# A change to a kernel

A Trainium2 kernel in Tile for eight cores. Each change is traced through the code before it is run; then its result is given, and at the end why.

## The inputs

From the reference program:

~~~python
kernel_name = 'mk_prb_d1_jaxref_r4_309c20'
def setup_float32(seed: int=0):
    np.random.seed(seed)
    _w = jnp.asarray
    def _L0_attn_setup():
        import jax, jax.numpy as jnp
        import numpy as np
        B, T, C = (8, 256, 512)
        def wkv(time_decay, time_first, k, v):
            w = -jnp.exp(time_decay)
            u = time_first
            b, t, c = k.shape
            k_t = jnp.transpose(k, (1, 0, 2))
            v_t = jnp.transpose(v, (1, 0, 2))
            def step(carry, kv):
                p, q, o = carry
                kt, vt = kv
                no = jnp.maximum(o, u + kt)
                A = jnp.exp(o - no)
                Bc = jnp.exp(u + kt - no)
                y = (A * p + Bc * vt) / (A * q + Bc)
                no2 = jnp.maximum(w + o, kt)
                A2 = jnp.exp(w + o - no2)
                B2 = jnp.exp(kt - no2)
                return ((A2 * p + B2 * vt, A2 * q + B2, no2), y)
            init = (jnp.zeros((b, c), k.dtype), jnp.zeros((b, c), k.dtype), jnp.full((b, c), -1e+38, k.dtype))
            _, y = jax.lax.scan(step, init, (k_t, v_t))
            return jnp.transpose(y, (1, 0, 2))
        key = jax.random.key(0)
        k1, k2, k3, k4, k5 = jax.random.split(key, 5)
        x = jax.random.normal(k1, (B, T, C), dtype=jnp.float32)
        W_rvk = jax.random.normal(k2, (3 * C, C), dtype=jnp.float32) / np.sqrt(C).astype(np.float32)
        W_out = jax.random.normal(k3, (C, C), dtype=jnp.float32) / np.sqrt(C).astype(np.float32)
        time_decay = jax.random.normal(k4, (C,), dtype=jnp.float32) * 0.1
        time_first = jax.random.normal(k5, (C,), dtype=jnp.float32) * 0.1
        return {'x': x, 'W_rvk': W_rvk, 'W_out': W_out, 'time_decay': time_decay, 'time_first': time_first}
    _L0_attn_in = _L0_attn_setup()
    def _L0_ffn_setup():
        import jax, jax.numpy as jnp
        import numpy as np
        B, S, H = (2, 512, 512)
        INTER = 256
        N_ROUTED = 8
        ZERO = 4
        TOTAL = N_ROUTED + ZERO
        TOP_K = 2
        SCALE = 1.5
        key = jax.random.key(0)
        k0, k1, k2, k3, k4, k5 = jax.random.split(key, 6)
        w = 0.02
        return {'hidden_states': jax.random.normal(k0, (B, S, H), jnp.float32), 'classifier_w': jax.random.normal(k1, (TOTAL, H), jnp.float32) * w, 'e_score_correction_bias': jax.random.normal(k2, (TOTAL,), jnp.float32) * w, 'gate_w': jax.random.normal(k3, (N_ROUTED, INTER, H), jnp.float32) * w, 'up_w': jax.random.normal(k4, (N_ROUTED, INTER, H), jnp.float32) * w, 'down_w': jax.random.normal(k5, (N_ROUTED, H, INTER), jnp.float32) * w}
    _L0_ffn_in = _L0_ffn_setup()
    _d = {'L0_attn_x': _L0_attn_in['x'], 'L0_attn_W_rvk': _L0_attn_in['W_rvk'], 'L0_attn_W_out': _L0_attn_in['W_out'], 'L0_attn_time_decay': _L0_attn_in['time_decay'], 'L0_attn_time_first': _L0_attn_in['time_first'], 'L0_ffn_classifier_w': _L0_ffn_in['classifier_w'], 'L0_ffn_e_score_correction_bias': _L0_ffn_in['e_score_correction_bias'], 'L0_ffn_gate_w': _L0_ffn_in['gate_w'], 'L0_ffn_up_w': _L0_ffn_in['up_w'], 'L0_ffn_down_w': _L0_ffn_in['down_w']}
    _x0 = _d['L0_attn_x']
    _d['L0_attn_x'] = jax.random.normal(jax.random.fold_in(jax.random.key(0), 1), (1, 2048, 512), dtype=_x0.dtype)
    del _x0
    return _d
def setup_inputs():
    return {k: jnp.asarray(v).astype(jnp.bfloat16) for k, v in setup_float32(0).items()}
~~~

## The kernel

This version passes the check below.

~~~python
from concourse import mybir
import concourse.bass as bass
from concourse.masks import make_identity
AX = ("core_a", "core_b", "hbm")
ACT = mybir.ActivationFunctionType
ALU = mybir.AluOpType
ENG = mybir.EngineType
X = mybir.AxisListType.X
BF = mybir.dt.bfloat16
F32 = mybir.dt.float32
NEG = -1e38
T = 256
NE = 8
def input_shard_spec():
    return {"L0_attn_x": (None, AX, None)}
def kernel(tc, ins, outs):
    nc = tc.nc
    with (
        tc.sbuf_pool(name="c", bufs=1) as cp,
        tc.sbuf_pool(name="wk", bufs=3) as wk,
        tc.psum_pool(name="po", bufs=1) as po,
        tc.psum_pool(name="pg", bufs=2) as pg,
        tc.psum_pool(name="pm", bufs=2) as pm,
    ):
        with tc.manual_schedule(engines={ENG.PE, ENG.Activation, ENG.DVE}):
            body(tc, nc, ins, outs, cp, wk, po, pg, pm)
def body(tc, nc, ins, outs, cp, wk, po, pg, pm):
    V, S, G, PE = nc.vector, nc.scalar, nc.gpsimd, nc.tensor
    out = outs[0]
    x = ins["L0_attn_x"]
    w_rvk, w_out = ins["L0_attn_W_rvk"], ins["L0_attn_W_out"]
    gw, uw, dw = ins["L0_ffn_gate_w"], ins["L0_ffn_up_w"], ins["L0_ffn_down_w"]
    cw, eb = ins["L0_ffn_classifier_w"], ins["L0_ffn_e_score_correction_bias"]
    td, tf = ins["L0_attn_time_decay"], ins["L0_attn_time_first"]
    xr = x[0].rearrange("(a p) d -> p a d", p=128)
    xs = [cp.tile([128, 512], BF, name=f"xs{a}") for a in range(2)]
    nc.sync.dma_start(out=xs[0][:], in_=xr[:, 0, :])
    S.dma_start(out=xs[1][:], in_=xr[:, 1, :])
    small = cp.tile([12, 512], BF, name="small")
    tdf = cp.tile([8, 128], BF, name="tdf")
    S.dma_start(out=tdf[0:4, :], in_=td[:].rearrange("(a p) -> a p", p=128))
    S.dma_start(out=tdf[4:8, :], in_=tf[:].rearrange("(a p) -> a p", p=128))
    S.dma_start(out=small[:], in_=cw[:, :])
    ebb = cp.tile([128, 12], BF, name="ebb")
    S.dma_start(out=ebb[:], in_=eb[:].unsqueeze(0).to_broadcast([128, 12]))
    S.preload_act_table(ACT.Exp)
    wpr = [cp.tile([128, 4, 512], BF, name=f"wpr{i}") for i in range(3)]
    wo = cp.tile([128, 4, 512], BF, name="wo")
    for i in (2, 1, 0):
        nc.sync.dma_start_transpose(wpr[i][:], w_rvk[i * 512 : (i + 1) * 512, :])
    gt = [cp.tile([128, 4, 512], BF, name=f"gt{e}") for e in range(NE // 2)]
    ut = [cp.tile([128, 4, 512], BF, name=f"ut{e}") for e in range(NE // 2)]
    dt_ = [cp.tile([128, 2, 1024], BF, name=f"dt{e}") for e in range(NE // 2)]
    def load_g(e):
        nc.sync.dma_start_transpose(gt[e][:], gw[2 * e : 2 * e + 2].rearrange("e i h -> (e i) h"))
    def load_u(e):
        nc.sync.dma_start_transpose(ut[e][:], uw[2 * e : 2 * e + 2].rearrange("e i h -> (e i) h"))
    def load_d(e):
        nc.sync.dma_start_transpose(dt_[e][:], dw[2 * e : 2 * e + 2].rearrange("e h i -> (e h) i"))
    load_g(0)
    load_u(0)
    load_d(0)
    ident = cp.tile([128, 128], BF, name="ident")
    junk = cp.tile([128, 512], BF, name="junk")
    V.memset(junk[:], 1.0)
    make_identity(nc, ident[:])
    eps = cp.tile([128, 2], F32, name="eps")
    G.memset(eps[:], -0.5)
    revt = cp.tile([128, T], F32, name="revt")
    G.iota(revt[:], pattern=[[-1, T]], base=T - 1, channel_multiplier=0, allow_small_or_imprecise_dtypes=True)
    fwdt = cp.tile([128, T], F32, name="fwdt")
    G.iota(fwdt[:], pattern=[[1, T]], base=0, channel_multiplier=0, allow_small_or_imprecise_dtypes=True)
    iota12 = cp.tile([128, 12], F32, name="iota12")
    G.iota(iota12[:], pattern=[[1, 12]], base=0, channel_multiplier=0, allow_small_or_imprecise_dtypes=True)
    for i in range(9):
        pj = pm.tile([128, 512], F32, name="pt")
        PE.matmul(pj[:], junk[:, 0:128], junk[:], start=True, stop=True)
    st = cp.tile([128, 2, 6], F32, name="st")
    mv = [cp.tile([128, 2], F32, name=f"mv{a}") for a in range(2)]
    rstd = [cp.tile([128, 1], F32, name=f"rstd{a}") for a in range(2)]
    vare = [cp.tile([128, 1], F32, name=f"vare{a}") for a in range(2)]
    xn = [cp.tile([128, 512], BF, name=f"xn{a}") for a in range(2)]
    for a in range(2):
        V.bn_stats(out=st[:, a, :], in_=xs[a][:])
        V.bn_aggr(out=mv[a][:], in_=st[:, a, :])
        V.tensor_scalar_add(vare[a][:], mv[a][:, 1:2], 1e-5)
        G.tensor_tensor(out=rstd[a][:], in0=vare[a][:], in1=eps[:, 0:1], op=ALU.pow)
    pt = pm.tile([128, 4, 256], BF, name="pt")
    PE.transpose(pt[:, 0, 16:24], tdf[0:8, :], ident[0:8, 0:8])
    for c in range(4):
        PE.transpose(pt[:, c, 0:12], small[0:12, c * 128 : (c + 1) * 128], ident[0:12, 0:12])
    tdt = cp.tile([128, 8], F32, name="tdt")
    cwt = cp.tile([128, 4, 12], BF, name="cwt")
    V.tensor_copy(tdt[:], pt[:, 0, 16:24])
    V.tensor_scalar(out=xn[0][:], in0=xs[0][:], scalar1=mv[0][:, 0:1], scalar2=rstd[0][:], op0=ALU.subtract, op1=ALU.mult)
    V.tensor_copy(cwt[:], pt[:, :, 0:12])
    V.tensor_scalar(out=xn[1][:], in0=xs[1][:], scalar1=mv[1][:, 0:1], scalar2=rstd[1][:], op0=ALU.subtract, op1=ALU.mult)
    wdec = cp.tile([128, 4], F32, name="wdec")
    nwdec = cp.tile([128, 4], F32, name="nwdec")
    hu = cp.tile([128, 4], F32, name="hu")
    S.activation(nwdec[:], tdt[:, 0:4], ACT.Exp)
    S.mul(wdec[:], nwdec[:], -1.0)
    S.mul(hu[:], tdt[:, 4:8], -0.5)
    dk = cp.tile([128, 4, T], F32, name="dk")
    dkf = cp.tile([128, 4, T], F32, name="dkf")
    tab = cp.tile([128, 3, 16], F32, name="tab")
    mytab = cp.tile([128, 3, 8], F32, name="mytab")
    G.memset(tab[:], 0.0)
    G.iota(tab[:, 0, 0:7], pattern=[[-T, 7]], base=6 * T, channel_multiplier=0, allow_small_or_imprecise_dtypes=True)
    G.memset(tab[:, 1, 0:7], 1.0)
    G.memset(tab[:, 2, 7:16], NEG)
    pid = G.partition_id()
    G.tensor_copy(mytab[:], tab[:, :, bass.ds(7 - pid, 8)])
    xnt = cp.tile([128, 4, T], BF, name="xnt")
    pts = [pm.tile([128, 4, 256], BF, name="pt") for _ in range(2)]
    for a in range(2):
        for c in range(4):
            PE.transpose(pts[c // 2][:, c % 2, a * 128 : (a + 1) * 128], xn[a][:, c * 128 : (c + 1) * 128], ident[:])
    S.activation(dk[:, 0, :], revt[:], ACT.Copy, scale=wdec[:, 0:1])
    V.tensor_copy(xnt[:, 0:2, :], pts[0][:, 0:2, :])
    S.copy(xnt[:, 2:4, :], pts[1][:, 0:2, :])
    ksb = cp.tile([128, 4, T], F32, name="ksb")
    vsb = cp.tile([128, 4, T], BF, name="vsb")
    thr = cp.tile([128, 4, T], BF, name="thr")
    def proj(i, h):
        ps = pg.tile([128, 2, T], F32, name="gu"[h])
        for j in range(2):
            d0 = (2 * h + j) * 128
            for c in range(4):
                PE.matmul(ps[:, j, :], wpr[i][:, c, d0 : d0 + 128], xnt[:, c, :], start=(c == 0), stop=(c == 3))
        return ps
    for c in range(1, 4):
        S.activation(dk[:, c, :], revt[:], ACT.Copy, scale=wdec[:, c : c + 1])
    for h in range(2):
        ps = proj(2, h)
        S.copy(ksb[:, 2 * h : 2 * h + 2, :], ps[:])
    lg = pm.tile([128, 4, 128], F32, name="pt")
    for a in range(2):
        for c in range(4):
            PE.matmul(lg[:, a, 0:12], xnt[:, c, a * 128 : (a + 1) * 128], cwt[:, c, :], start=(c == 0), stop=(c == 3))
    for h in range(2):
        ps = proj(1, h)
        S.copy(vsb[:, 2 * h : 2 * h + 2, :], ps[:])
    summ = cp.tile([128, 3, 4], F32, name="summ")
    nego = cp.tile([128, 4], F32, name="nego")
    kd = cp.tile([128, 4, T], F32, name="kd")
    ke = cp.tile([128, 4, T], F32, name="ke")
    scr = cp.tile([128, T], F32, name="scr")
    for c in range(4):
        V.tensor_tensor_reduce(out=kd[:, c, :], in0=ksb[:, c, :], in1=dk[:, c, :], scale=1.0, scalar=NEG, op0=ALU.add, op1=ALU.max, accum_out=summ[:, 0, c : c + 1])
        if c % 2:
            V.tensor_scalar_mul(nego[:, c - 1 : c + 1], summ[:, 0, c - 1 : c + 1], -1.0)
    for c in range(4):
        S.activation(ke[:, c, :], kd[:, c, :], ACT.Exp, bias=nego[:, c : c + 1], accum_out=summ[:, 1, c : c + 1])
    mx = cp.tile([128, 2], F32, name="mx")
    pr = cp.tile([128, 2, 12], F32, name="pr")
    sm = cp.tile([128, 2], F32, name="sm")
    bi = cp.tile([128, 2, 12], F32, name="bi")
    m8 = cp.tile([128, 2, 8], F32, name="m8")
    i8 = cp.tile([128, 2, 8], mybir.dt.uint32, name="i8")
    i8f = cp.tile([128, 2, 8], F32, name="i8f")
    wt = cp.tile([128, 2, 12], F32, name="wt")
    wt2 = cp.tile([128, 2, 12], F32, name="wt2")
    wtb = cp.tile([128, 2, 8], BF, name="wtb")
    wz = cp.tile([128, 2], F32, name="wz")
    V.tensor_reduce(out=mx[:], in_=lg[:, 0:2, 0:12], axis=X, op=ALU.max, negate=True)
    for a in range(2):
        S.activation(pr[:, a, :], lg[:, a, 0:12], ACT.Exp, bias=mx[:, a : a + 1], accum_out=sm[:, a : a + 1])
    for c in range(4):
        V.tensor_tensor_reduce(out=scr[:], in0=ke[:, c, :], in1=vsb[:, c, :], scale=1.0, scalar=0.0, op0=ALU.mult, op1=ALU.add, accum_out=summ[:, 2, c : c + 1])
    allsum = cp.tile([128, 8, 12], F32, name="allsum")
    with tc.collective(replica_groups=[list(range(8))], shared_outs=[allsum[:]], sems=1) as cc:
        (recv,) = cc.sems
        cc.remote_dma_broadcast_einops(allsum[:], summ[:].rearrange("p a b -> p (a b)"), remote_sem=recv, repeat="R p f -> S p R f")
        cc.wait_inc(recv, 16, acquire=[allsum[:]])
    for e in range(1, NE // 2):
        load_g(e)
        load_u(e)
        load_d(e)
        if e == 2:
            nc.sync.dma_start_transpose(wo[:], w_out[:, :])
    for h in range(2):
        ps = proj(0, h)
        S.activation(thr[:, 2 * h : 2 * h + 2, :], ps[:], ACT.Tanh, scale=0.5)
    for c in range(4):
        S.activation(dkf[:, c, :], fwdt[:], ACT.Copy, scale=wdec[:, c : c + 1])
    V.reciprocal(sm[:], sm[:])
    for a in range(2):
        V.tensor_scalar_mul(pr[:, a, :], pr[:, a, :], sm[:, a : a + 1])
    V.tensor_add(bi[:], pr[:], ebb[:].unsqueeze(1).to_broadcast([128, 2, 12]))
    for a in range(2):
        V.max(out=m8[:, a, :], in_=bi[:, a, :])
    for a in range(2):
        V.max_index(out=i8[:, a, :], in_max=m8[:, a, :], in_values=bi[:, a, :])
    V.tensor_scalar_mul(pr[:], pr[:], 1.5)
    V.tensor_copy(i8f[:], i8[:])
    for a in range(2):
        V.scalar_tensor_tensor(out=wt[:, a, :], in0=iota12[:], scalar=i8f[:, a, 0:1], in1=pr[:, a, :], op0=ALU.is_equal, op1=ALU.mult)
        V.scalar_tensor_tensor(out=wt2[:, a, :], in0=iota12[:], scalar=i8f[:, a, 1:2], in1=pr[:, a, :], op0=ALU.is_equal, op1=ALU.mult)
    V.tensor_add(wt[:], wt[:], wt2[:])
    V.tensor_copy(wtb[:], wt[:, :, 0:8])
    V.tensor_reduce(out=wz[:], in_=wt[:, :, 8:12], axis=X, op=ALU.add)
    wbc = cp.tile([128, NE, T], BF, name="wbc")
    def bcast(e2):
        pb = pm.tile([128, 2, T], F32, name="pt")
        for j in range(2):
            for a in range(2):
                PE.matmul(pb[:, j, a * 128 : (a + 1) * 128], wtb[:, a, 2 * e2 + j : 2 * e2 + j + 1].to_broadcast([128, 128]), ident[:], start=True, stop=True)
        S.copy(wbc[:, 2 * e2 : 2 * e2 + 2, :], pb[:])
    oloc = cp.tile([128, 4, T + 1], F32, name="oloc")
    zloc = cp.tile([128, 4, T], F32, name="zloc")
    zc = cp.tile([128, 4, T], F32, name="zc")
    G.memset(oloc[:, :, 0], NEG)
    G.tensor_tensor(out=zc[:], in0=dkf[:], in1=ksb[:], op=ALU.subtract)
    for c in range(4):
        V.tensor_tensor_scan(out=oloc[:, c, 1:], data0=wdec[:, c : c + 1].to_broadcast([128, T]), data1=ksb[:, c, :], initial=NEG, op0=ALU.add, op1=ALU.max)
    G.tensor_tensor(out=zloc[:], in0=oloc[:, :, 0:T], in1=ksb[:], op=ALU.subtract)
    acc = [po.tile([128, 512], F32, name=f"acc{a}") for a in range(2)]
    def gate_up(e):
        pgt = pg.tile([128, 2, T], F32, name="g")
        put = pg.tile([128, 2, T], F32, name="u")
        for w, ps in ((gt[e // 2], pgt), (ut[e // 2], put)):
            for j in range(2):
                i0 = (e % 2) * 256 + j * 128
                for c in range(4):
                    PE.matmul(ps[:, j, :], w[:, c, i0 : i0 + 128], xnt[:, c, :], start=(c == 0), stop=(c == 3))
        s = wk.tile([128, 2, T], BF, name="s")
        S.activation(s[:], pgt[:], ACT.Silu)
        return e, put, s
    def act(e, put, s):
        uu = wk.tile([128, 2, T], BF, name="uu")
        ac = wk.tile([128, 2, T], BF, name="ac")
        V.tensor_mul(uu[:], put[:], wbc[:, e, :].unsqueeze(1).to_broadcast([128, 2, T]))
        V.tensor_mul(ac[:], s[:], uu[:])
        return e, ac
    def down(e, ac, a, stop=False):
        for j in range(2):
            PE.matmul(acc[a][:], ac[:, j, a * 128 : (a + 1) * 128], dt_[e // 2][:, j, (e % 2) * 512 : (e % 2 + 1) * 512], start=(e == 0 and j == 0), stop=stop and j == 1)
    g0 = gate_up(0)
    bcast(0)
    bcast(1)
    a0 = act(*g0)
    g1 = gate_up(1)
    bcast(2)
    bcast(3)
    a1 = act(*g1)
    for e, ac in (a0, a1):
        for a in range(2):
            down(e, ac, a)
    wd = cp.tile([128, 4, 8], F32, name="wd")
    for c in range(4):
        V.scalar_tensor_tensor(out=wd[:, c, :], in0=mytab[:, 0, :], scalar=wdec[:, c : c + 1], in1=mytab[:, 2, :], op0=ALU.mult, op1=ALU.add)
    asv = allsum[:].rearrange("p r (a c) -> p a c r", a=3)
    oc = cp.tile([128, 4, 8], F32, name="oc")
    O = cp.tile([128, 4], F32, name="O")
    ec = cp.tile([128, 4, 8], F32, name="ec")
    qc = cp.tile([128, 4, 8], F32, name="qc")
    qc2 = cp.tile([128, 4, 8], F32, name="qc2")
    P0 = cp.tile([128, 4], F32, name="P0")
    Q0 = cp.tile([128, 4], F32, name="Q0")
    pfull = cp.tile([128, 4, T + 1], BF, name="pfull")
    qfull = cp.tile([128, 4, T + 1], BF, name="qfull")
    z = cp.tile([128, 4, T], F32, name="z")
    a2 = cp.tile([128, 4, T], BF, name="a2")
    b2 = cp.tile([128, 4, T], BF, name="b2")
    bv = cp.tile([128, 4, T], BF, name="bv")
    sg = cp.tile([128, 4, T], BF, name="sg")
    t1 = cp.tile([128, 4, T], BF, name="t1")
    t2 = cp.tile([128, 4, T], F32, name="t2")
    t3 = cp.tile([128, 4, T], BF, name="t3")
    r1 = cp.tile([128, 4, T], F32, name="r1")
    r2 = cp.tile([128, 4, T], F32, name="r2")
    yt = cp.tile([128, 4, T], BF, name="yt")
    V.tensor_add(oc[:], asv[:, 0], wd[:])
    V.tensor_reduce(out=O[:], in_=oc[:], axis=X, op=ALU.max)
    V.tensor_sub(oc[:], oc[:], O[:].unsqueeze(2).to_broadcast([128, 4, 8]))
    S.activation(ec[:], oc[:], ACT.Exp)
    for c in range(4):
        V.scalar_tensor_tensor(out=z[:, c, :], in0=zc[:, c, :], scalar=O[:, c : c + 1], in1=zloc[:, c, :], op0=ALU.add, op1=ALU.max)
        S.activation(r1[:, c, :], z[:, c, :], ACT.Relu, bias=wdec[:, c : c + 1])
        S.activation(r2[:, c, :], z[:, c, :], ACT.Relu, bias=nwdec[:, c : c + 1], scale=-1.0)
        S.activation(b2[:, c, :], r1[:, c, :], ACT.Exp, scale=-1.0)
        S.activation(a2[:, c, :], r2[:, c, :], ACT.Exp, scale=-1.0)
        G.tensor_tensor(out=bv[:, c, :], in0=b2[:, c, :], in1=vsb[:, c, :], op=ALU.mult)
    V.tensor_mul(ec[:], ec[:], mytab[:, 1, :].unsqueeze(1).to_broadcast([128, 4, 8]))
    V.tensor_mul(qc[:], ec[:], asv[:, 1])
    V.tensor_mul(qc2[:], ec[:], asv[:, 2])
    V.tensor_reduce(out=Q0[:], in_=qc[:], axis=X, op=ALU.add)
    V.tensor_reduce(out=P0[:], in_=qc2[:], axis=X, op=ALU.add)
    V.tensor_copy(qfull[:, :, 0], Q0[:])
    V.tensor_copy(pfull[:, :, 0], P0[:])
    V.tensor_scalar(out=thr[:], in0=thr[:], scalar1=0.5, scalar2=0.5, op0=ALU.mult, op1=ALU.add)
    for c in range(4):
        S.activation(sg[:, c, :], z[:, c, :], ACT.Tanh, bias=hu[:, c : c + 1], scale=0.5)
    def scan(c):
        V.tensor_tensor_scan(out=qfull[:, c, 1:], data0=a2[:, c, :], data1=b2[:, c, :], initial=Q0[:, c : c + 1], op0=ALU.mult, op1=ALU.add)
        V.tensor_tensor_scan(out=pfull[:, c, 1:], data0=a2[:, c, :], data1=bv[:, c, :], initial=P0[:, c : c + 1], op0=ALU.mult, op1=ALU.add)
        V.tensor_scalar(out=sg[:, c, :], in0=sg[:, c, :], scalar1=0.5, scalar2=0.5, op0=ALU.mult, op1=ALU.add)
        V.scalar_tensor_tensor(out=t2[:, c, :], in0=qfull[:, c, 0:T], scalar=-1.0, in1=sg[:, c, :], op0=ALU.add, op1=ALU.mult)
        G.tensor_tensor(out=t1[:, c, :], in0=pfull[:, c, 0:T], in1=vsb[:, c, :], op=ALU.subtract)
    def scan2(c):
        V.tensor_mul(t1[:, c, :], t1[:, c, :], sg[:, c, :])
        V.tensor_add(t1[:, c, :], t1[:, c, :], vsb[:, c, :])
        G.tensor_tensor(out=t3[:, c, :], in0=t1[:, c, :], in1=thr[:, c, :], op=ALU.mult)
    scan(0)
    g2 = gate_up(2)
    scan(1)
    scan2(0)
    a2_ = act(*g2)
    for a in range(2):
        down(*a2_, a)
    g3 = gate_up(3)
    scan(2)
    scan2(1)
    a3_ = act(*g3)
    for a in range(2):
        down(*a3_, a)
    scan(3)
    scan2(2)
    scan2(3)
    S.activation(t2[:], t2[:], ACT.Ln, bias=1.0)
    S.activation(t2[:], t2[:], ACT.Exp, scale=-1.0)
    g4 = gate_up(4)
    V.tensor_mul(yt[:], t3[:], t2[:])
    a4_ = act(*g4)
    res = cp.tile([128, 2, 512], F32, name="res")
    for a in range(2):
        V.scalar_tensor_tensor(out=res[:, a, :], in0=xn[a][:], scalar=wz[:, a : a + 1], in1=xs[a][:], op0=ALU.mult, op1=ALU.add)
    prev = a4_
    for e in range(5, NE):
        g = gate_up(e)
        for a in range(2):
            down(*prev, a)
        if e == 6:
            for a in range(2):
                for c in range(4):
                    PE.matmul(acc[a][:], yt[:, c, a * 128 : (a + 1) * 128], wo[:, c, :], start=False, stop=False)
        prev = act(*g)
    of = [cp.tile([128, 512], BF, name=f"of{a}") for a in range(2)]
    every = [cp.tile([128, 8, 512], BF, name=f"every{a}") for a in range(2)]
    outv = out[0].rearrange("(r a p) d -> a p r d", r=8, a=2)
    for a in range(2):
        down(*prev, a, stop=True)
    with tc.collective(replica_groups=[list(range(8))], shared_outs=[every[0][:], every[1][:]], sems=2) as cc:
        for a in range(2):
            V.tensor_add(of[a][:], acc[a][:], res[:, a, :])
            cc.remote_dma_broadcast_einops(every[a][:], of[a][:], remote_sem=cc.sems[a], repeat="R p f -> S p R f")
            cc.wait_inc(cc.sems[a], 16, acquire=[every[a][:]])
    for a in range(2):
        nc.sync.dma_start(out=outv[a], in_=every[a][:])
~~~

## The check

Each version is built for the chip and then run in the instruction-level simulator with its race detector on. The run must end, and the outputs must be finite and agree with the reference within bounds. A version can fail by a data race, a semaphore race, a deadlock, NaN or inf, wrong values, a read of memory that it has not written, or a refusal by the build. The simulator fills memory that was never written with NaN and refuses most reads of bytes that still belong to an earlier tile. Tile gives a tile its slot at its first write; tiles of one tag take their slots in the order in which the code first writes them, while other ready work may be reordered; a deadlock over slots is found when the kernel is built.

## Change 1, to the kernel above

~~~diff
--- before.py
+++ after.py
@@ -1,6 +1,9 @@
 from concourse import mybir
 import concourse.bass as bass
+from concourse.kernels.custom_comms.operand import get_peer_info
+from concourse.libnrt import PhysicalAddress
 from concourse.masks import make_identity
+from concourse.replica_groups import logical_to_physical_core_id
 AX = ("core_a", "core_b", "hbm")
 ACT = mybir.ActivationFunctionType
 ALU = mybir.AluOpType
@@ -69,7 +72,7 @@
     revt = cp.tile([128, T], F32, name="revt")
     G.iota(revt[:], pattern=[[-1, T]], base=T - 1, channel_multiplier=0, allow_small_or_imprecise_dtypes=True)
     fwdt = cp.tile([128, T], F32, name="fwdt")
-    G.iota(fwdt[:], pattern=[[1, T]], base=0, channel_multiplier=0, allow_small_or_imprecise_dtypes=True)
+    G.iota(fwdt[:], pattern=[[1, T]], base=1, channel_multiplier=0, allow_small_or_imprecise_dtypes=True)
     iota12 = cp.tile([128, 12], F32, name="iota12")
     G.iota(iota12[:], pattern=[[1, 12]], base=0, channel_multiplier=0, allow_small_or_imprecise_dtypes=True)
     for i in range(9):
@@ -100,7 +103,8 @@
     hu = cp.tile([128, 4], F32, name="hu")
     S.activation(nwdec[:], tdt[:, 0:4], ACT.Exp)
     S.mul(wdec[:], nwdec[:], -1.0)
-    S.mul(hu[:], tdt[:, 4:8], -0.5)
+    G.tensor_tensor(out=hu[:], in0=nwdec[:], in1=tdt[:, 4:8], op=ALU.subtract)
+    G.tensor_scalar_mul(hu[:], hu[:], 0.5)
     dk = cp.tile([128, 4, T], F32, name="dk")
     dkf = cp.tile([128, 4, T], F32, name="dkf")
     tab = cp.tile([128, 3, 16], F32, name="tab")
@@ -179,6 +183,9 @@
         load_d(e)
         if e == 2:
             nc.sync.dma_start_transpose(wo[:], w_out[:, :])
+    kw = cp.tile([128, 4, T], F32, name="kw")
+    for c in range(4):
+        S.activation(kw[:, c, :], ksb[:, c, :], ACT.Identity, bias=nwdec[:, c : c + 1])
     for h in range(2):
         ps = proj(0, h)
         S.activation(thr[:, 2 * h : 2 * h + 2, :], ps[:], ACT.Tanh, scale=0.5)
@@ -208,45 +215,59 @@
                 PE.matmul(pb[:, j, a * 128 : (a + 1) * 128], wtb[:, a, 2 * e2 + j : 2 * e2 + j + 1].to_broadcast([128, 128]), ident[:], start=True, stop=True)
         S.copy(wbc[:, 2 * e2 : 2 * e2 + 2, :], pb[:])
     oloc = cp.tile([128, 4, T + 1], F32, name="oloc")
-    zloc = cp.tile([128, 4, T], F32, name="zloc")
-    zc = cp.tile([128, 4, T], F32, name="zc")
+    mloc = cp.tile([128, 4, T], F32, name="mloc")
+    mc = cp.tile([128, 4, T], F32, name="mc")
     G.memset(oloc[:, :, 0], NEG)
-    G.tensor_tensor(out=zc[:], in0=dkf[:], in1=ksb[:], op=ALU.subtract)
+    G.tensor_tensor(out=mc[:], in0=dkf[:], in1=ksb[:], op=ALU.subtract)
     for c in range(4):
         V.tensor_tensor_scan(out=oloc[:, c, 1:], data0=wdec[:, c : c + 1].to_broadcast([128, T]), data1=ksb[:, c, :], initial=NEG, op0=ALU.add, op1=ALU.max)
-    G.tensor_tensor(out=zloc[:], in0=oloc[:, :, 0:T], in1=ksb[:], op=ALU.subtract)
+    G.tensor_tensor(out=mloc[:], in0=oloc[:, :, 0:T], in1=kw[:], op=ALU.subtract)
     acc = [po.tile([128, 512], F32, name=f"acc{a}") for a in range(2)]
-    def gate_up(e):
+    def gate_up(e, t0=0, n=T):
         pgt = pg.tile([128, 2, T], F32, name="g")
         put = pg.tile([128, 2, T], F32, name="u")
         for w, ps in ((gt[e // 2], pgt), (ut[e // 2], put)):
             for j in range(2):
                 i0 = (e % 2) * 256 + j * 128
                 for c in range(4):
-                    PE.matmul(ps[:, j, :], w[:, c, i0 : i0 + 128], xnt[:, c, :], start=(c == 0), stop=(c == 3))
+                    PE.matmul(ps[:, j, 0:n], w[:, c, i0 : i0 + 128], xnt[:, c, t0 : t0 + n], start=(c == 0), stop=(c == 3))
+        return e, pgt, put, t0, n
+    def act_silu(e, pgt, put, t0, n, last=None):
         s = wk.tile([128, 2, T], BF, name="s")
-        S.activation(s[:], pgt[:], ACT.Silu)
-        return e, put, s
-    def act(e, put, s):
-        uu = wk.tile([128, 2, T], BF, name="uu")
+        h = wk.tile([128, 2, T], BF, name="h")
         ac = wk.tile([128, 2, T], BF, name="ac")
-        V.tensor_mul(uu[:], put[:], wbc[:, e, :].unsqueeze(1).to_broadcast([128, 2, T]))
-        V.tensor_mul(ac[:], s[:], uu[:])
-        return e, ac
-    def down(e, ac, a, stop=False):
-        for j in range(2):
-            PE.matmul(acc[a][:], ac[:, j, a * 128 : (a + 1) * 128], dt_[e // 2][:, j, (e % 2) * 512 : (e % 2 + 1) * 512], start=(e == 0 and j == 0), stop=stop and j == 1)
+        S.activation(s[:, :, 0:n], pgt[:, :, 0:n], ACT.Silu)
+        V.tensor_mul(h[:, :, 0:n], put[:, :, 0:n], s[:, :, 0:n])
+        (last or G).tensor_tensor(out=ac[:, :, 0:n], in0=h[:, :, 0:n], in1=wbc[:, e, t0 : t0 + n].unsqueeze(1).to_broadcast([128, 2, n]), op=ALU.mult)
+        return e, ac, t0, n
+    def act_tanh(e, pgt, put, t0, n):
+        th = wk.tile([128, 2, T], BF, name="th")
+        ub = wk.tile([128, 2, T], BF, name="ub")
+        h = wk.tile([128, 2, T], BF, name="h")
+        ac = wk.tile([128, 2, T], BF, name="ac")
+        S.activation(th[:], pgt[:], ACT.Tanh, scale=0.5)
+        S.activation(ub[:], put[:], ACT.Copy, scale=0.5)
+        V.scalar_tensor_tensor(out=h[:], in0=th[:], scalar=1.0, in1=pgt[:], op0=ALU.add, op1=ALU.mult)
+        G.tensor_tensor(out=ub[:], in0=ub[:], in1=wbc[:, e, :].unsqueeze(1).to_broadcast([128, 2, T]), op=ALU.mult)
+        V.tensor_mul(ac[:], h[:], ub[:])
+        return e, ac, t0, n
+    def down(e, ac, t0, n, a, stop=False, cols=((0, 512),)):
+        for c0, c1 in cols:
+            for j in range(2):
+                o = a * 128 - t0
+                PE.matmul(acc[a][:, c0:c1], ac[:, j, o : o + 128], dt_[e // 2][:, j, (e % 2) * 512 + c0 : (e % 2) * 512 + c1], start=(e == 0 and j == 0), stop=stop and j == 1)
+    def down2(x):
+        down(*x, 0)
+        down(*x, 1)
     g0 = gate_up(0)
+    a0 = act_silu(*g0)
     bcast(0)
     bcast(1)
-    a0 = act(*g0)
     g1 = gate_up(1)
+    a1 = act_silu(*g1)
     bcast(2)
     bcast(3)
-    a1 = act(*g1)
-    for e, ac in (a0, a1):
-        for a in range(2):
-            down(e, ac, a)
+    S.preload_act_table(ACT.Exp)
     wd = cp.tile([128, 4, 8], F32, name="wd")
     for c in range(4):
         V.scalar_tensor_tensor(out=wd[:, c, :], in0=mytab[:, 0, :], scalar=wdec[:, c : c + 1], in1=mytab[:, 2, :], op0=ALU.mult, op1=ALU.add)
@@ -260,7 +281,7 @@
     Q0 = cp.tile([128, 4], F32, name="Q0")
     pfull = cp.tile([128, 4, T + 1], BF, name="pfull")
     qfull = cp.tile([128, 4, T + 1], BF, name="qfull")
-    z = cp.tile([128, 4, T], F32, name="z")
+    m = cp.tile([128, 4, T], F32, name="m")
     a2 = cp.tile([128, 4, T], BF, name="a2")
     b2 = cp.tile([128, 4, T], BF, name="b2")
     bv = cp.tile([128, 4, T], BF, name="bv")
@@ -271,17 +292,33 @@
     r1 = cp.tile([128, 4, T], F32, name="r1")
     r2 = cp.tile([128, 4, T], F32, name="r2")
     yt = cp.tile([128, 4, T], BF, name="yt")
+    res = cp.tile([128, 2, 512], F32, name="res")
     V.tensor_add(oc[:], asv[:, 0], wd[:])
     V.tensor_reduce(out=O[:], in_=oc[:], axis=X, op=ALU.max)
     V.tensor_sub(oc[:], oc[:], O[:].unsqueeze(2).to_broadcast([128, 4, 8]))
     S.activation(ec[:], oc[:], ACT.Exp)
-    for c in range(4):
-        V.scalar_tensor_tensor(out=z[:, c, :], in0=zc[:, c, :], scalar=O[:, c : c + 1], in1=zloc[:, c, :], op0=ALU.add, op1=ALU.max)
-        S.activation(r1[:, c, :], z[:, c, :], ACT.Relu, bias=wdec[:, c : c + 1])
-        S.activation(r2[:, c, :], z[:, c, :], ACT.Relu, bias=nwdec[:, c : c + 1], scale=-1.0)
-        S.activation(b2[:, c, :], r1[:, c, :], ACT.Exp, scale=-1.0)
-        S.activation(a2[:, c, :], r2[:, c, :], ACT.Exp, scale=-1.0)
-        G.tensor_tensor(out=bv[:, c, :], in0=b2[:, c, :], in1=vsb[:, c, :], op=ALU.mult)
+    def decays(h):
+        hs = slice(2 * h, 2 * h + 2)
+        for c in (2 * h, 2 * h + 1):
+            V.scalar_tensor_tensor(out=m[:, c, :], in0=mc[:, c, :], scalar=O[:, c : c + 1], in1=mloc[:, c, :], op0=ALU.add, op1=ALU.max)
+        S.activation(r1[:, hs, :], m[:, hs, :], ACT.Relu)
+        S.activation(r2[:, hs, :], m[:, hs, :], ACT.Relu, scale=-1.0)
+        S.activation(b2[:, hs, :], r1[:, hs, :], ACT.Exp, scale=-1.0)
+        S.activation(a2[:, hs, :], r2[:, hs, :], ACT.Exp, scale=-1.0)
+        G.tensor_tensor(out=bv[:, hs, :], in0=b2[:, hs, :], in1=vsb[:, hs, :], op=ALU.mult)
+    def gate(c):
+        S.activation(sg[:, c, :], m[:, c, :], ACT.Tanh, bias=hu[:, c : c + 1], scale=0.5)
+    def scan(c):
+        V.tensor_tensor_scan(out=qfull[:, c, 1:], data0=a2[:, c, :], data1=b2[:, c, :], initial=Q0[:, c : c + 1], op0=ALU.mult, op1=ALU.add)
+        V.tensor_tensor_scan(out=pfull[:, c, 1:], data0=a2[:, c, :], data1=bv[:, c, :], initial=P0[:, c : c + 1], op0=ALU.mult, op1=ALU.add)
+        G.tensor_tensor(out=t1[:, c, :], in0=pfull[:, c, 0:T], in1=vsb[:, c, :], op=ALU.subtract)
+    def mix(c):
+        V.tensor_scalar(out=sg[:, c, :], in0=sg[:, c, :], scalar1=0.5, scalar2=0.5, op0=ALU.mult, op1=ALU.add)
+        V.scalar_tensor_tensor(out=t2[:, c, :], in0=qfull[:, c, 0:T], scalar=-1.0, in1=sg[:, c, :], op0=ALU.add, op1=ALU.mult)
+        V.tensor_mul(t1[:, c, :], t1[:, c, :], sg[:, c, :])
+        V.tensor_add(t1[:, c, :], t1[:, c, :], vsb[:, c, :])
+        G.tensor_tensor(out=t3[:, c, :], in0=t1[:, c, :], in1=thr[:, c, :], op=ALU.mult)
+    decays(0)
     V.tensor_mul(ec[:], ec[:], mytab[:, 1, :].unsqueeze(1).to_broadcast([128, 4, 8]))
     V.tensor_mul(qc[:], ec[:], asv[:, 1])
     V.tensor_mul(qc2[:], ec[:], asv[:, 2])
@@ -290,61 +327,81 @@
     V.tensor_copy(qfull[:, :, 0], Q0[:])
     V.tensor_copy(pfull[:, :, 0], P0[:])
     V.tensor_scalar(out=thr[:], in0=thr[:], scalar1=0.5, scalar2=0.5, op0=ALU.mult, op1=ALU.add)
-    for c in range(4):
-        S.activation(sg[:, c, :], z[:, c, :], ACT.Tanh, bias=hu[:, c : c + 1], scale=0.5)
-    def scan(c):
-        V.tensor_tensor_scan(out=qfull[:, c, 1:], data0=a2[:, c, :], data1=b2[:, c, :], initial=Q0[:, c : c + 1], op0=ALU.mult, op1=ALU.add)
-        V.tensor_tensor_scan(out=pfull[:, c, 1:], data0=a2[:, c, :], data1=bv[:, c, :], initial=P0[:, c : c + 1], op0=ALU.mult, op1=ALU.add)
-        V.tensor_scalar(out=sg[:, c, :], in0=sg[:, c, :], scalar1=0.5, scalar2=0.5, op0=ALU.mult, op1=ALU.add)
-        V.scalar_tensor_tensor(out=t2[:, c, :], in0=qfull[:, c, 0:T], scalar=-1.0, in1=sg[:, c, :], op0=ALU.add, op1=ALU.mult)
-        G.tensor_tensor(out=t1[:, c, :], in0=pfull[:, c, 0:T], in1=vsb[:, c, :], op=ALU.subtract)
-    def scan2(c):
-        V.tensor_mul(t1[:, c, :], t1[:, c, :], sg[:, c, :])
-        V.tensor_add(t1[:, c, :], t1[:, c, :], vsb[:, c, :])
-        G.tensor_tensor(out=t3[:, c, :], in0=t1[:, c, :], in1=thr[:, c, :], op=ALU.mult)
+    gate(0)
+    gate(1)
     scan(0)
     g2 = gate_up(2)
+    down2(a0)
+    down2(a1)
+    a2_ = act_tanh(*g2)
+    decays(1)
     scan(1)
-    scan2(0)
-    a2_ = act(*g2)
-    for a in range(2):
-        down(*a2_, a)
+    mix(0)
+    gate(2)
+    gate(3)
     g3 = gate_up(3)
+    down2(a2_)
+    a3_ = act_tanh(*g3)
     scan(2)
-    scan2(1)
-    a3_ = act(*g3)
-    for a in range(2):
-        down(*a3_, a)
+    mix(1)
+    g4 = gate_up(4)
+    down2(a3_)
+    a4_ = act_tanh(*g4)
     scan(3)
-    scan2(2)
-    scan2(3)
+    mix(2)
+    mix(3)
     S.activation(t2[:], t2[:], ACT.Ln, bias=1.0)
     S.activation(t2[:], t2[:], ACT.Exp, scale=-1.0)
-    g4 = gate_up(4)
+    g5 = gate_up(5)
+    down2(a4_)
+    a5_ = act_silu(*g5)
     V.tensor_mul(yt[:], t3[:], t2[:])
-    a4_ = act(*g4)
-    res = cp.tile([128, 2, 512], F32, name="res")
     for a in range(2):
         V.scalar_tensor_tensor(out=res[:, a, :], in0=xn[a][:], scalar=wz[:, a : a + 1], in1=xs[a][:], op0=ALU.mult, op1=ALU.add)
-    prev = a4_
-    for e in range(5, NE):
-        g = gate_up(e)
-        for a in range(2):
-            down(*prev, a)
-        if e == 6:
-            for a in range(2):
-                for c in range(4):
-                    PE.matmul(acc[a][:], yt[:, c, a * 128 : (a + 1) * 128], wo[:, c, :], start=False, stop=False)
-        prev = act(*g)
+    def wout(a):
+        for c in range(4):
+            PE.matmul(acc[a][:], yt[:, c, a * 128 : (a + 1) * 128], wo[:, c, :], start=False, stop=False)
     of = [cp.tile([128, 512], BF, name=f"of{a}") for a in range(2)]
-    every = [cp.tile([128, 8, 512], BF, name=f"every{a}") for a in range(2)]
+    g60 = gate_up(6, 0, 128)
+    a60 = act_silu(*g60)
+    down2(a5_)
+    g70 = gate_up(7, 0, 128)
+    a70 = act_silu(*g70, last=V)
+    wout(0)
+    down(*a60, 0)
+    g61 = gate_up(6, 128, 128)
+    a61 = act_silu(*g61)
+    down(*a70, 0, stop=True)
+    V.tensor_add(of[0][:], acc[0][:], res[:, 0, :])
+    g71 = gate_up(7, 128, 128)
+    a71 = act_silu(*g71, last=V)
+    wout(1)
+    down(*a61, 1)
+    halves = ((0, 256), (256, 512))
+    for c0, c1 in halves:
+        down(*a71, 1, stop=True, cols=((c0, c1),))
+    for c0, c1 in halves:
+        V.tensor_add(of[1][:, c0:c1], acc[1][:, c0:c1], res[:, 1, c0:c1])
+    pieces = ((0, 0, 512), (1, 0, 256), (1, 256, 512))
+    every = [cp.tile([128, 8, c1 - c0], BF, name=f"every{i}") for i, (_, c0, c1) in enumerate(pieces)]
     outv = out[0].rearrange("(r a p) d -> a p r d", r=8, a=2)
-    for a in range(2):
-        down(*prev, a, stop=True)
-    with tc.collective(replica_groups=[list(range(8))], shared_outs=[every[0][:], every[1][:]], sems=2) as cc:
-        for a in range(2):
-            V.tensor_add(of[a][:], acc[a][:], res[:, a, :])
-            cc.remote_dma_broadcast_einops(every[a][:], of[a][:], remote_sem=cc.sems[a], repeat="R p f -> S p R f")
-            cc.wait_inc(cc.sems[a], 16, acquire=[every[a][:]])
-    for a in range(2):
-        nc.sync.dma_start(out=outv[a], in_=every[a][:])
+    with tc.collective(replica_groups=[list(range(8))], shared_outs=[t[:] for t in every], sems=3) as cc:
+        for arm in tc.SwitchCoreId([ENG.Pool, ENG.SP], n=128):
+            rank = arm.logical % 8
+            base = arm.logical - rank
+            def place(r):
+                return PhysicalAddress.from_phys(logical_to_physical_core_id(base + r, arm.node_id_4))
+            to = get_peer_info(arm.pa, place(0))
+            total = sum(bin(get_peer_info(place(r), place(0)).peer_dma_mask).count("1") for r in range(8))
+            for i, (a, c0, c1) in enumerate(pieces):
+                cc.remote_dma(
+                    every[i][:, rank, :],
+                    of[a][:, c0:c1],
+                    remote_sem=cc.sems[i],
+                    pid=to.peer_pid,
+                    routing_id=to.peer_routing_id,
+                    dma_engine_mask=to.peer_dma_mask,
+                )
+                if rank == 0:
+                    cc.wait_inc(cc.sems[i], total, acquire=[every[i][:]])
+                    nc.sync.dma_start(out=outv[a, :, :, c0:c1], in_=every[i][:])
~~~

### Trace

1. The hunks, in the diff's order.
 - Imports: `get_peer_info`, `PhysicalAddress`, `logical_to_physical_core_id`.
 - `fwdt` iota base 0 to 1.
 - `hu` is now built on G from `nwdec` and `tdt`.
 - New SBUF tile `kw` [128,4,256] fp32, written on S from `ksb`.
 - `zloc`/`zc` become `mloc`/`mc`. `gate_up` gains `t0, n`. `act` splits into `act_silu` and `act_tanh`, with `wk` tags `s, h, ac, th, ub`. `down` gains `t0, n, cols`. The calls around `bcast` move, and an Exp table preload is added.
 - `z` becomes `m`; the decays move into `decays(h)`, `gate(c)`, `scan(c)` and `mix(c)`; `res` moves up.
 - The expert sequence is reordered and experts 6 and 7 are split by token half.
 - The final broadcast becomes a gather to rank 0, with three `every` tiles, three semaphores and a core switch.

2. Algebra of `hu` and `m`. Does the shift by the decay cancel? `mloc = oloc - kw = oloc - k - nwdec = zloc + wdec`, and `mc = (t+1)*wdec - k = zc + wdec`, so `m = z + wdec`. The gate evaluates `0.5*m + 0.5*(nwdec - tf)`, which is `0.5*z - 0.5*tf`, the old value. `r1 = Relu(m)` equals the old `Relu(z + wdec)`; `r2 = Relu(-m)` equals the old `Relu(-z + nwdec)`. The values agree. The G operands of `hu`, `nwdec` and `tdt`, are SBUF tiles already written, so GpSimd touches no PSUM there.

3. `act_tanh`: `h = (tanh(g/2)+1)*g`, `ub = 0.5*u*wbc`, product `g*sigmoid(g)*u*wbc`. This is silu(g)*u*weight. The VectorE instruction `in0=th[:]`, `in1=pgt[:]` has one PSUM input, within the limit that the Trainium skill gives on the PSUM page (at most one PSUM tensor input per VectorE instruction). G reads only `ub` and `wbc`, both SBUF.

4. `act_silu`: S writes `s`, V writes `h` from `put` (PSUM) and `s`, then `(last or G)` writes `ac` from `h` and `wbc[:, e, t0 : t0 + n]`. Who writes `wbc`, and is the write ahead of each read in the code? The only writer is in `bcast(e2)`: `S.copy(wbc[:, 2 * e2 : 2 * e2 + 2, :], pb[:])`. The calls now stand thus:
 - `g0 = gate_up(0)`
 - `a0 = act_silu(*g0)` reads `wbc[:, 0, 0:256]` on G
 - `bcast(0)` writes `wbc[:, 0:2, :]`
 - `bcast(1)` writes `wbc[:, 2:4, :]`
 - `g1 = gate_up(1)`
 - `a1 = act_silu(*g1)` reads `wbc[:, 1, 0:256]`
 - `bcast(2)`, `bcast(3)` write `wbc[:, 4:8, :]`
 
 The old order had `bcast(0)`, `bcast(1)` and then `a0 = act(*g0)`.

5. Can anything save the first read? `wbc = cp.tile([128, NE, T], BF, name="wbc")` is followed by no memset and no other writer before `a0`. The functions run at their call: `act_silu` issues its `tensor_tensor` when called, not later. Tile derives dependencies from the order of the accesses in the code, so `bcast(0)` after the read becomes a write-after-read edge, with the copy waiting for the G multiply. Letting ready work on G move does not help: the edge pins the copy behind the read. So expert 0's multiply reads bytes that nothing has written, on every core and every schedule. `a1` is fine, since row 1 is written by `bcast(0)` before it; e=2 to 7 come after `bcast(3)`.

6. What form does that take? `wbc` has no write before this read, so it has not even been given a slot when the read is met. Either the build or simulator refuses the read of unwritten memory, or the bytes are NaN, giving `ac` of expert 0 NaN, which `down2(a0)` adds into both `acc` banks. The direct description is a read of memory never written.

7. Slots of `ac` (three). First-write order: a0, a1, a2, a3, a4, a5, a60, a70, a61, a71. a3 needs a0 released: `down2(a0)` is issued before. a61 needs a5: `down2(a5)` is issued before. a71 needs a60: `down(*a60, 0)` is issued before. Closed. For `g`/`u` (two slots each), g2 needs g0's readers, which are in `act_silu(*g0)`, issued earlier; g61 needs g60, read by `a60` already. No cycle appears.

8. PSUM: `acc` 2 banks, `g` and `u` 2 each, `pt` 2, in all 8 banks, unchanged. `down` indices: a60 has t0=0, a=0, so `o=0`; a61 has t0=128, a=1, so `o=0`; full tiles have `o` 0 and 128. In `gate_up`, start at j=1 clears the written bits of the bank, yet j=0 has finished its sum, and the skill's PSUM page says the data stays. Columns n to 255 go unread. For the halves of a71, `start` is False and the bits of columns 0 to 511 were set by expert 0. Both `V.tensor_add` reads come after both matmul groups in the code.

9. `decays(0)` covers c=0,1 and `decays(1)` covers c=2,3. `scan(0)`, `scan(1)` need c 0 and 1; `scan(2)` comes after `decays(1)`; `gate(2)`, `gate(3)` come before `mix(2)`, `mix(3)`. `t2` is written for all c before the Ln. `yt` is written before `wout`. Closed.

10. Gather: each rank writes `every[i][:, rank, :]` on rank 0, 8 ranks over three pieces of 512, 256 and 256 columns. Rank 0 waits for `total`, a sum of mask popcounts over all eight senders, before each store. A full count means every engine of every sender has posted. Only rank 0 stores `out`; whether the other cores' outputs are compared is not shown, so it is a secondary doubt that does not carry the verdict.

11. Weighing. Step 5 is certain and is met early, long before the gather; the doubt in step 10 is only possible. Steps 7 and 9 close. The forecast is that the run ends on the read of `wbc[:, 0, :]` by expert 0's multiply, before `bcast(0)` has written it. NaN in the output is the alternative label if the read itself is let through.

Verdict before the run: it reads memory that it has not written, or goes out of bounds (chance of passing: 4 in 100).

### Result

The version read memory that it had not written, or went out of bounds.

~~~text
concourse.bass_interp.WorkerFailure: Worker process crashed during simulation: 4 (exit code 1), 7 (exit code 1)
Worker 4 raised RuntimeError: Attempt to read data for sbuf tensor wbc_389 (id: 73) accessed memory that's uninitialized
(The other workers' errors are in this exception's `raised`, and on stderr.)
~~~

## Why change 1 failed

Another version passed the same check. Against the failing version (the hunks that bear on the fault; 2 others are left out):

~~~diff
--- before.py
+++ after.py
@@ -235,9 +235,13 @@
     def act_silu(e, pgt, put, t0, n, last=None):
         s = wk.tile([128, 2, T], BF, name="s")
         h = wk.tile([128, 2, T], BF, name="h")
-        ac = wk.tile([128, 2, T], BF, name="ac")
         S.activation(s[:, :, 0:n], pgt[:, :, 0:n], ACT.Silu)
         V.tensor_mul(h[:, :, 0:n], put[:, :, 0:n], s[:, :, 0:n])
+        if last is None and e < 2:
+            return e, h, t0, n
+        return weigh(e, h, t0, n, last)
+    def weigh(e, h, t0, n, last=None):
+        ac = wk.tile([128, 2, T], BF, name="ac")
         (last or G).tensor_tensor(out=ac[:, :, 0:n], in0=h[:, :, 0:n], in1=wbc[:, e, t0 : t0 + n].unsqueeze(1).to_broadcast([128, 2, n]), op=ALU.mult)
         return e, ac, t0, n
     def act_tanh(e, pgt, put, t0, n):
@@ -251,22 +255,27 @@
         G.tensor_tensor(out=ub[:], in0=ub[:], in1=wbc[:, e, :].unsqueeze(1).to_broadcast([128, 2, T]), op=ALU.mult)
         V.tensor_mul(ac[:], h[:], ub[:])
         return e, ac, t0, n
-    def down(e, ac, t0, n, a, stop=False, cols=((0, 512),)):
-        for c0, c1 in cols:
+    def outs_of(a):
+        return [(acc[0], 0, 512)] if a == 0 else [(acc[1], 0, 256), (acc1b[0], 256, 512)]
+    acc1b = []
+    def down(e, ac, t0, n, a, stop=False):
+        for ps, c0, c1 in outs_of(a):
             for j in range(2):
                 o = a * 128 - t0
-                PE.matmul(acc[a][:, c0:c1], ac[:, j, o : o + 128], dt_[e // 2][:, j, (e % 2) * 512 + c0 : (e % 2) * 512 + c1], start=(e == 0 and j == 0), stop=stop and j == 1)
+                PE.matmul(ps[:, 0 : c1 - c0], ac[:, j, o : o + 128], dt_[e // 2][:, j, (e % 2) * 512 + c0 : (e % 2) * 512 + c1], start=(e == 0 and j == 0), stop=stop and j == 1)
     def down2(x):
         down(*x, 0)
         down(*x, 1)
     g0 = gate_up(0)
-    a0 = act_silu(*g0)
+    h0 = act_silu(*g0)
+    g1 = gate_up(1)
     bcast(0)
-    bcast(1)
-    g1 = gate_up(1)
-    a1 = act_silu(*g1)
-    bcast(2)
-    bcast(3)
+    a0 = weigh(*h0)
+    h1 = act_silu(*g1)
+    a1 = weigh(*h1)
+    for i in range(1, 4):
+        bcast(i)
+    acc1b.append(pm.tile([128, 512], F32, name="pt"))
     S.preload_act_table(ACT.Exp)
     wd = cp.tile([128, 4, 8], F32, name="wd")
     for c in range(4):
~~~

The failing version calls `a0 = act_silu(*g0)` before `bcast(0)`. Inside `act_silu`, the Pool multiply reads `wbc[:, e, t0 : t0 + n]`, which for expert 0 is `wbc[:, 0, 0:256]`. The only writer of `wbc` is `S.copy(wbc[:, 2 * e2 : 2 * e2 + 2, :], pb[:])` in `bcast`, and the first such call comes later in the code. Tile takes dependencies from code order, so the copy is ordered behind the read and no schedule puts it first. The message names `wbc_389` as uninitialized; it does not name the instruction, but expert 0's multiply is the only read of `wbc` ahead of a write to the same rows, so it is the one. The passing kernel called `bcast(0)` before `a0 = act(*g0)`.

The repair splits the multiply into `weigh` and makes `act_silu` return `h` for `e < 2`; `bcast(0)` now precedes `a0 = weigh(*h0)`. Experts 0 and 1 need rows 0 and 1, both written by `bcast(0)`. That cures the fault.

A chip would be harmed too: by the code, expert 0's product would use whatever bytes SBUF held, and `down2(a0)` adds it into both accumulators. Not run on a chip. The rule comes from the code and the message.

The trace in hindsight. The deciding step was 4, with step 5 closing the escape through reordering. Step 6 left open whether the read is refused or yields NaN; the message settles it: refused in the simulation, so the build did not stop it. Step 8's sums were recounted: `acc` 2, `g` 2, `u` 2, `pt` 2, in all 8 banks. Step 7's first-write order of ten `ac` tiles recounts too. Step 10's doubt about the other cores' outputs rested on an unprinted comparison; this result leaves it open, since the run stopped earlier. The printed hunks of the repair do not touch the gather, but two hunks are left out, so its pass does not settle the doubt from what is shown.

To carry over. When calls are reordered around a helper that reads a shared tile, list that tile's writers and confirm that the one covering each row read comes earlier in the code, because Tile turns a later write into one that waits for the read.
